# A change to a kernel

A Trainium2 kernel in Tile for eight cores. Each change is traced through the code before it is run; then its result is given, and at the end why.

## The inputs

From the reference program:

~~~python
kernel_name = 'mk_metaformer_d1_conv_nchw256_95ed28'
~~~

The reference program's inputs, by name, type and shape, before any split over the cores:

~~~text
x: bfloat16 [1, 256, 96, 96]
L0_conv_Wq: bfloat16 [256, 256]
L0_conv_bq: bfloat16 [256]
L0_conv_Wk: bfloat16 [256, 256]
L0_conv_bk: bfloat16 [256]
L0_conv_Wv: bfloat16 [256, 256]
L0_conv_bv: bfloat16 [256]
L0_ffn_attention_mask: bfloat16 [8, 1, 1, 4096]
L0_ffn_wr: bfloat16 [256, 1]
L0_ffn_br: bfloat16 [1]
L0_ffn_w1: bfloat16 [256, 1024]
L0_ffn_b1: bfloat16 [1024]
L0_ffn_w2: bfloat16 [1024, 256]
L0_ffn_b2: bfloat16 [256]
~~~

## The kernel

This version passes the check below.

~~~python
import contextlib
import numpy as np
import ml_dtypes
from concourse import mybir, bass
from concourse.libnrt import PhysicalAddress, get_fabric
from concourse.replica_groups import logical_to_physical_core_id
BF = mybir.dt.bfloat16
F32 = mybir.dt.float32
F16 = mybir.dt.float16
ALU = mybir.AluOpType
ACTF = mybir.ActivationFunctionType
AX = mybir.AxisListType
ET = mybir.EngineType
C, H, W = 256, 96, 96
NT = 1152
KSEL = 4607
NF = 23
def input_shard_spec():
    return {}
def _freqs():
    paired = [(0, 0), (0, 1), (1, 0), (1, 1), (1, -1)]
    single = [(-2, l) for l in (-2, -1, 0, 1)] + [(k, -2) for k in (-1, 0, 1)]
    return paired, single
def _bases():
    paired, single = _freqs()
    ana = np.zeros((8, 9, 128, NF), np.float64)
    syn = np.zeros((8, NF, 2, NT), np.float64)
    for r in range(8):
        rows = [4 * r + np.arange(4), 32 + 4 * r + np.arange(4), 64 + 2 * r + np.arange(2), 80 + 2 * r + np.arange(2)]
        h = np.repeat(np.concatenate(rows), 96)
        w = np.tile(np.arange(96), 12)
        j = 0
        for (k, l) in paired + single:
            th = 2 * np.pi * ((k * h + l * w) % 96) / 96.0
            cs, sn = np.cos(th), np.sin(th)
            is_single = (k, l) in single
            m = 1.0 if (is_single or (k, l) == (0, 0)) else 2.0
            ana[r, :, :, j] = cs.reshape(9, 128)
            syn[r, j, 0] = m * cs
            if is_single:
                syn[r, j, 1] = sn
            j += 1
            if (k, l) == (0, 0):
                continue
            ana[r, :, :, j] = sn.reshape(9, 128)
            syn[r, j, 0] = m * sn
            if is_single:
                syn[r, j, 1] = -cs
            j += 1
        assert j == NF
    b = ml_dtypes.bfloat16
    return ana.transpose(0, 2, 1, 3).astype(b).copy(), syn.astype(b).copy()
def _root_of(arm):
    base = arm.logical - arm.logical % 8
    z = PhysicalAddress.from_phys(logical_to_physical_core_id(base, arm.node_id_4), node_id=arm.node_id_4)
    mask = get_fabric().get_dma_mask(arm.pa.rid, int(arm.pa.se_id), z.rid, int(z.se_id))
    return z, mask
def kernel(tc, ins, outs):
    nc = tc.nc
    x, out = ins["x"], outs[0]
    pre, ffn = "L0_conv_", "L0_ffn_"
    v, a, g, pe = nc.vector, nc.scalar, nc.gpsimd, nc.tensor
    ana_np, syn_np = _bases()
    ana_d = nc.inline_tensor(ana_np, name="ana_basis")
    syn_d = nc.inline_tensor(syn_np, name="syn_basis")
    id_d = nc.inline_tensor(np.eye(128).astype(ml_dtypes.bfloat16), name="ident")
    pcol_d = nc.inline_tensor(np.arange(128, dtype=np.float32).reshape(128, 1).copy(), name="pcol")
    with (
        tc.sbuf_pool(name="sb", bufs=1) as sb,
        tc.sbuf_pool(name="wk", bufs=3) as wk,
        tc.psum_pool(name="psC", bufs=1) as psC,
        tc.tile_pool(name="dr", bufs=1, space=bass.MemoryType.DRAM) as dr,
        tc.manual_schedule(engines={ET.PE, ET.Activation, ET.DVE, ET.Pool, ET.SP}),
    ):
        stack = contextlib.ExitStack()
        upper = contextlib.ExitStack()
        psA = stack.enter_context(tc.psum_pool(name="psA", bufs=2))
        psB = upper.enter_context(tc.psum_pool(name="psB", bufs=3))
        def pA(name="pa"):
            return psA.tile([128, 2, 512], F32, name=name, tag="A")
        def fill(ap, n):
            for _ in range(n):
                pe.matmul(ap, ones[:], ones[:, 0:1].to_broadcast([128, ap.shape[-1]]), start=True, stop=True)
        def pB(shape, dt=F32, name="pb"):
            return psB.tile(shape, dt, name=name, tag="B")
        def pC(shape, dt=F32, name="pc"):
            return psC.tile(shape, dt, name=name, tag="C")
        def recip_b(dst, src):
            with nc.allow_low_precision(reason="the factor multiplies bf16 data"):
                v.reciprocal(dst, src)
        ident = sb.tile([128, 128], BF, name="ident")
        a.dma_start(out=ident[:], in_=id_d[:])
        wv_n = sb.tile([128, 2, 256], BF, name="wv_n")
        wq_n = sb.tile([128, 2, 256], BF, name="wq_n")
        ones = sb.tile([128, 128], BF, name="ones")
        v.memset(ones[:], 1.0)
        mcol = sb.tile([128, 1], BF, name="mcol")
        v.memset(mcol[:], 1.0 / 256)
        bq_p = sb.tile([1, 261], BF, name="bq_p")
        bq3 = sb.tile([128, 768], BF, name="bq3")
        g.memset(bq3[:], 0.0)
        g.memset(bq3[32:33, :], 1.0)
        fc = sb.tile([128, 128], BF, name="fc")
        g.memset(fc[:], 0.0)
        cmo = sb.tile([128, 128], BF, name="cmo")
        v.memset(cmo[:], -1.0 / 256)
        warm = sb.tile([128, 1], F32, name="warm")
        a.activation(warm[:], ones[:, 0:1], ACTF.Sqrt)
        xc = sb.tile([128, 2, 3, 384], BF, name="xc")
        xv = x[0].rearrange("(q p) (t h) w -> p q t (h w)", p=128, t=3)
        ana = sb.tile([128, 9, NF], BF, name="ana")
        syn = [sb.tile([128, 2, 3, 384], BF, name=f"syn{q}") for q in range(2)]
        v.memset(syn[0][:], 0.0)
        g.memset(syn[1][:], 0.0)
        for arm in tc.SwitchCoreId([ET.SP], n=128):
            r = arm.logical % 8
            for t in range(2):
                nc.sync.dma_start(out=xc[:, :, t, :], in_=xv[:, :, t, r * 384:(r + 1) * 384])
            for i in range(2):
                o0 = i * 1536 + r * 192
                nc.sync.dma_start(out=xc[:, :, 2, i * 192:(i + 1) * 192], in_=xv[:, :, 2, o0:o0 + 192])
        nc.sync.dma_start(out=wv_n[:], in_=ins[pre + "Wv"].rearrange("(q p) c -> p q c", p=128))
        nc.sync.dma_start(out=wq_n[:], in_=ins[pre + "Wq"].rearrange("(q p) c -> p q c", p=128))
        for arm in tc.SwitchCoreId([ET.SP], n=128):
            r = arm.logical % 8
            nc.sync.dma_start(out=ana[:], in_=ana_d[r])
            for q in range(2):
                nc.sync.dma_start(out=syn[q][q * NF:(q + 1) * NF], in_=syn_d[r].rearrange("p j (t f) -> p j t f", t=3))
        nc.sync.dma_start(out=bq_p[0:1, 3:259], in_=ins[pre + "bq"].rearrange("(o n) -> o n", o=1))
        rows = sb.tile([14, 128], BF, name="rows")
        nc.sync.dma_start(out=rows[0:8, :], in_=ins[ffn + "b1"].rearrange("(m p) -> m p", p=128))
        nc.sync.dma_start(out=rows[8:10, :], in_=ins[ffn + "b2"].rearrange("(m p) -> m p", p=128))
        nc.sync.dma_start(out=rows[10:12, :], in_=ins[ffn + "wr"].rearrange("(m p) o -> m (p o)", p=128))
        nc.sync.dma_start(out=rows[12:14, :], in_=ins[pre + "bv"].rearrange("(m p) -> m p", p=128))
        w1 = sb.tile([128, 2, 1024], BF, name="w1")
        nc.sync.dma_start(out=w1[:], in_=ins[ffn + "w1"].rearrange("(q p) n -> p q n", p=128))
        br_b = sb.tile([128, 1], BF, name="br_b")
        nc.sync.dma_start(out=br_b[:], in_=ins[ffn + "br"].rearrange("(o n) -> o n", o=1).to_broadcast([128, 1]))
        pcol = sb.tile([128, 1], F32, name="pcol")
        nc.sync.dma_start(out=pcol[:], in_=pcol_d[:])
        w2 = sb.tile([128, 8, 256], BF, name="w2")
        nc.sync.dma_start(out=w2[:], in_=ins[ffn + "w2"].rearrange("(m p) n -> p m n", p=128))
        mmall = sb.tile([128, 8, 2, 4], F32, name="mmall")
        fall = sb.tile([128, 8, 2, NF], F16, name="fall")
        call = [sb.tile([128, 8, 2 if i == 0 else 1], F32, name=f"call{i}") for i in range(3)]
        big = [sb.tile([128, 7, 384], BF, name=f"big{n}") for n in range(4)]
        big += [sb.tile([128, 8, 192], BF, name=f"big{n}") for n in range(4, 8)]
        with tc.collective(
            replica_groups=[list(range(8))],
            shared_outs=[mmall[:], fall[:], *[c_[:] for c_ in call], *[b_[:] for b_ in big]],
            sems=21,
        ) as cc:
            sems = cc.sems
            cmd = sb.tile([128, 128], BF, name="cmd")
            v.tensor_scalar(cmd[:], ident[:], -1.0 / 256, None, ALU.add)
            identh = sb.tile([128, 128], F16, name="identh")
            v.tensor_copy(identh[:], ident[:])
            fill(psA.tile([128, 512], F32, name="pwm", tag="A")[:], 6)
            def transposes(src):
                pt = psA.tile([128, 2, 256], BF, name="pt", tag="A")
                for qc in range(2):
                    for qo in range(2):
                        pe.transpose(pt[:, qc, qo * 128:(qo + 1) * 128], src[:, qo, qc * 128:(qc + 1) * 128], ident[:])
                return pt
            def filler(n):
                fill(psA.tile([128, 512], F32, name="pwm", tag="A")[:], n)
            wqt = sb.tile([128, 2, 261], BF, name="wqt")
            wvt = sb.tile([128, 2, 256], BF, name="wvt")
            wvc = sb.tile([128, 2, 256], BF, name="wvc")
            def center(dst, srcs, halves=(0, 1)):
                for qo in halves:
                    for qi in range(2):
                        pe.matmul(dst(qo), (cmd if qo == qi else cmo)[:], srcs(qi), start=(qi == 0), stop=(qi == 1))
            mm = sb.tile([128, 2, 4], F32, name="mm")
            aab = sb.tile([128, 2, 3, 384], F16, name="aab")
            st1 = sb.tile([128, 9, 2], F32, name="st1")
            m2 = sb.tile([128, 9], F32, name="m2")
            rstd1 = sb.tile([128, 9], BF, name="rstd1")
            rb = sb.tile([128, 3, 384], BF, name="rb")
            xn = sb.tile([128, 2, 3, 384], BF, name="xn")
            xsq = [wk.tile([128, 2, 384], BF, name="xsq") for _ in range(3)]
            ax0 = sb.tile([128, 2, 384], BF, name="ax0")
            ax12 = [sb.tile([128, 2, 384], BF, name=f"ax12{q}") for q in range(2)]
            pst = pC([128, 9, 2], name="pst")
            prb = [None] * 3
            xms = {}
            def xm_half(t, q):
                xms[t, q] = pB([128, 384], name="xm") if (t, q) in ((0, 1), (2, 1)) else psA.tile([128, 384], F32, name="xm", tag="A")
                center(lambda _: xms[t, q][:], lambda qi: xc[:, qi, t, :], (q,))
            def xm_abs(t, q):
                a.activation((ax0[:, q] if t == 0 else ax12[q][:, t - 1, :]), xms[t, q][:], ACTF.Abs)
            def sums(t):
                for j in range(3):
                    for k, s_ in enumerate((xc[:, :, t, :], xsq[t][:])):
                        for qi in range(2):
                            pe.matmul(pst[:, 3 * t + j, k:k + 1], s_[:, qi, j * 128:(j + 1) * 128], mcol[:], start=(qi == 0), stop=(qi == 1))
            def var(sl, i):
                if i == 0:
                    v.tensor_copy(st1[:, sl, 0], pst[:, sl, 0])
                elif i == 1:
                    v.tensor_tensor(m2[:, sl], st1[:, sl, 0], st1[:, sl, 0], ALU.mult)
                else:
                    v.scalar_tensor_tensor(m2[:, sl], pst[:, sl, 1], 1e-6, m2[:, sl], ALU.add, ALU.subtract)
            def inv_sqrt(dst, src):
                v.reciprocal(src, src)
                a.activation(dst, src, ACTF.Sqrt)
            def bcast(col, dst, idx):
                for n, i in enumerate(idx):
                    pe.transpose(dst[:, n * 128:(n + 1) * 128], col[:, i:i + 1].to_broadcast([128, 128]), ident[:])
            def rstd_rows(t):
                prb[t] = pB([128, 384], BF, name="prb")
                bcast(rstd1, prb[t], [3 * t + j for j in range(3)])
            def extremes(src, n, q, k):
                s_ = wk.tile([128, 768], F16, name="scr")
                dst = s_[:, 0:384] if len(src.shape) == 2 else s_[:].rearrange("p (t f) -> p t f", t=2)
                if k == 0:
                    v.tensor_scalar(dst, src, 1.0 / 255, 0.0, ALU.mult, ALU.max, accum_out=mm[:, n, q:q + 1])
                else:
                    v.tensor_scalar(dst, src, -1.0, -60000.0, ALU.mult, ALU.max, accum_out=mm[:, n, 2 + q:3 + q])
            def scaled0(q):
                v.tensor_tensor(aab[:, q, 0, :], ax0[:, q, :], prb0[:], ALU.mult)
            def scaled12(q):
                v.tensor_tensor(aab[:, q, 1:3, :], ax12[q][:], prb12[:], ALU.mult)
            vc = sb.tile([128, 2, 3, 384], BF, name="vc")
            def value(t, halves=(0, 1)):
                for qo in halves:
                    late = (t, qo) == (2, 1)
                    pv = pB([128, 384], name="pv")
                    for qi in range(2):
                        pe.matmul(pv[:], wvc[:, qi, qo * 128:(qo + 1) * 128], xn[:, qi, t, :], start=(qi == 0), stop=(qi == 1))
                    if late:
                        v.tensor_scalar(vc[:, qo, t, :], pv[:], cols[:, 12 + qo:13 + qo], None, ALU.add)
                    else:
                        a.activation(vc[:, qo, t, :], pv[:], ACTF.Identity, bias=cols[:, 12 + qo:13 + qo])
            w1c = sb.tile([128, 2, 1024], BF, name="w1c")
            s0_, s12 = slice(0, 3), slice(3, 9)
            v.tensor_tensor(xsq[0][:], xc[:, :, 0, :], xc[:, :, 0, :], ALU.mult)
            v.tensor_tensor(xsq[1][:], xc[:, :, 1, :], xc[:, :, 1, :], ALU.mult)
            xm_half(0, 0)
            xm_abs(0, 0)
            sums(0)
            xm_half(0, 1)
            for i in range(3):
                var(s0_, i)
            inv_sqrt(rstd1[:, s0_], m2[:, s0_])
            xm_abs(0, 1)
            v.tensor_tensor(xsq[2][:], xc[:, :, 2, :], xc[:, :, 2, :], ALU.mult)
            sums(1)
            xm_half(1, 0)
            xm_abs(1, 0)
            rstd_rows(0)
            prb0 = prb[0]
            sums(2)
            rstd_rows(0)
            a.copy(rb[:, 0, :], prb[0][:])
            xm_half(1, 1)
            xm_abs(1, 1)
            g.tensor_tensor(xn[:, :, 0, :], xc[:, :, 0, :], rb[:, 0:1, :].to_broadcast([128, 2, 384]), ALU.mult)
            scaled0(0)
            var(s12, 0)
            scaled0(1)
            var(s12, 1)
            extremes(aab[:, 0, 0, :], 0, 0, 0)
            var(s12, 2)
            inv_sqrt(rstd1[:, s12], m2[:, s12])
            for q in range(2):
                xm_half(2, q)
                xm_abs(2, q)
            extremes(aab[:, 0, 0, :], 0, 0, 1)
            extremes(aab[:, 1, 0, :], 0, 1, 0)
            extremes(aab[:, 1, 0, :], 0, 1, 1)
            def rows12():
                p_ = pB([128, 2, 384], BF, name="prb12")
                for t in range(2):
                    bcast(rstd1, p_[:, t, :], [3 * (t + 1) + j for j in range(3)])
                return p_
            prb12 = rows12()
            pt_v = transposes(wv_n)
            a.copy(wvt[:], pt_v[:])
            pw = psA.tile([128, 14], BF, name="pw", tag="A")
            pe.transpose(pw[:], rows[:], ident[0:14, 0:14])
            cols = sb.tile([128, 14], F32, name="cols")
            a.copy(cols[:], pw[:])
            prb12b = rows12()
            a.copy(rb[:, 1:3, :], prb12b[:])
            scaled12(0)
            pair = []
            for op in (ALU.max, ALU.min):
                pair.append(wk.tile([128, 384], F16, name="pair"))
                i16 = mybir.dt.int16
                g.tensor_tensor(pair[-1][:].bitcast(i16), aab[:, 0, 1, :].bitcast(i16), aab[:, 0, 2, :].bitcast(i16), op)
            scaled12(1)
            extremes(aab[:, 1, 1:3, :], 1, 1, 0)
            extremes(aab[:, 1, 1:3, :], 1, 1, 1)
            extremes(pair[0][:], 1, 0, 0)
            extremes(pair[1][:], 1, 0, 1)
            pv_ = psA.tile([128, 2, 256], F32, name="pvc", tag="A")
            center(lambda q: pv_[:, q, :], lambda q: wvt[:, q, :])
            a.copy(wvc[:], pv_[:])
            pt_q = transposes(wq_n)
            a.copy(wqt[:, :, 3:259], pt_q[:])
            value(0)
            pw1s = []
            for k in range(2):
                p1 = pA("pw1")
                center(lambda q: p1[:, q, :], lambda q: w1[:, q, k * 512:(k + 1) * 512])
                pw1s.append(p1)
            i0 = cc.remote_dma_broadcast_einops(mmall[:].rearrange("p r t k -> p r (t k)"), mm[:].rearrange("p t k -> p (t k)"), remote_sem=sems[0], repeat="R p f -> S p R f")
            cc.wait_inc(sems[0], i0, acquire=[mmall[:]])
            def normalised(t, e):
                e.tensor_tensor(xn[:, :, t, :], xc[:, :, t, :], rb[:, t:t + 1, :].to_broadcast([128, 2, 384]), ALU.mult)
            normalised(1, g)
            g.tensor_copy(bq_p[0:1, 0:3], bq_p[0:1, 256:259])
            g.tensor_copy(bq_p[0:1, 259:261], bq_p[0:1, 3:5])
            normalised(2, g)
            for t, o0 in enumerate((3, 0, 5)):
                g.tensor_copy(bq3[0:1, t * 256:(t + 1) * 256], bq_p[0:1, o0:o0 + 256])
            g.tensor_copy(wqt[:, :, 0:3], wqt[:, :, 256:259])
            g.tensor_copy(wqt[:, :, 259:261], wqt[:, :, 3:5])
            wrb = sb.tile([128, 2], BF, name="wrb")
            g.tensor_copy(wrb[:], cols[:, 10:12])
            mx = sb.tile([128, 4], F32, name="mx")
            v.tensor_reduce(mx[:], mmall[:].rearrange("p r t k -> p k (r t)"), axis=AX.X, op=ALU.max)
            sc = sb.tile([128, 2], F32, name="sc")
            bi = sb.tile([128, 2], F32, name="bi")
            den = sb.tile([128, 2], F32, name="den")
            v.scalar_tensor_tensor(den[:], mx[:, 2:4], 1.0 / 255, mx[:, 0:2], ALU.mult, ALU.add)
            v.reciprocal(sc[:], den[:])
            for q in range(2):
                v.tensor_scalar(bi[:, q:q + 1], mx[:, 2 + q:3 + q], sc[:, q:q + 1], 1024.5 + 1.0 / 4096, ALU.mult, ALU.add)
            qh = sb.tile([128, 2, 3, 384], F16, name="qh")
            qt = sb.tile([128, 9, 256], BF, name="qt")
            pq = [None] * 3
            def quant(t):
                for q in range(2):
                    if t == 2:
                        a.activation(qh[:, q, t, :], aab[:, q, t, :], ACTF.Identity, scale=sc[:, q:q + 1], bias=bi[:, q:q + 1])
                    else:
                        v.tensor_scalar(qh[:, q, t, :], aab[:, q, t, :], sc[:, q:q + 1], bi[:, q:q + 1], ALU.mult, ALU.add)
                pq[t] = pB([128, 3, 256], F16, name="pq")
                for q in range(2):
                    for j in range(3):
                        pe.transpose(pq[t][:, j, q * 128:(q + 1) * 128], qh[:, q, t, j * 128:(j + 1) * 128], identh[:])
            def unbias(t):
                v.tensor_scalar(qt[:, 3 * t:3 * t + 3, :], pq[t][:], -1025.0, None, ALU.add)
            def dft(t):
                for i in range(3 * t, 3 * t + 3):
                    for q in range(2):
                        pe.matmul(pf[:, q, 0:NF], qt[:, i, q * 128:(q + 1) * 128], ana[:, i, :], start=(i == 0), stop=(i == 8))
            for t in range(3):
                quant(t)
            for k in range(2):
                a.copy(w1c[:, :, k * 512:(k + 1) * 512], pw1s[k][:])
            pf = pA("pf")
            for t in range(3):
                unbias(t)
                dft(t)
            fl = sb.tile([128, 2, NF], F16, name="fl")
            v.tensor_scalar(fl[:], pf[:, :, 0:NF], 1.0 / 16, None, ALU.mult)
            i1 = cc.remote_dma_broadcast_einops(fall[:].rearrange("p r q f -> p r (q f)"), fl[:].rearrange("p q f -> p (q f)"), remote_sem=sems[1], repeat="R p f -> S p R f")
            cc.wait_inc(sems[1], i1, acquire=[fall[:]])
            value(1)
            value(2, (0,))
            pfa = pA("pfa")
            pfc = pfa[0:2 * NF, 0, 0:128]
            for r in range(8):
                pe.matmul(pfc, fall[:, r, :, :].rearrange("p q f -> p (q f)"), identh[:], start=(r == 0), stop=(r == 7))
            v.tensor_scalar(fc[0:2 * NF], pfc, 16.0 / (H * W), None, ALU.mult)
            value(2, (1,))
            fq = sb.tile([128, 2, 3, 384], BF, name="fq")
            x1 = sb.tile([128, 2, 3, 384], BF, name="x1")
            xs = sb.tile([128, 2, 3, 384], BF, name="xs")
            mk = sb.tile([128, 3, 8], BF, name="mk")
            mkx = sb.tile([128, 3, 17, 8], BF, name="mkx")
            v2 = sb.tile([128, 9], F32, name="v2")
            rm = sb.tile([128, 18], BF, name="rm")
            rstd2, mr2 = rm[:, 0:9], rm[:, 9:18]
            w16 = sb.tile([128, 9], F16, name="w16")
            sq, s2 = {}, {}
            def js(j):
                return slice(j * 128, (j + 1) * 128)
            upper.close()
            psQ = upper.enter_context(tc.psum_pool(name="psQ", bufs=1))
            psB = upper.enter_context(tc.psum_pool(name="psM", bufs=1))
            pris = {}
            def parts(j, q):
                if (j, q) == (2, 0):
                    pri = [pB([128, 384], name="pri0")[:], pC([128, 384], name="pri1")[:]]
                else:
                    p_ = pA("pri")
                    pri = [p_[:, k, 0:384] for k in range(2)]
                    pris[j, q] = p_
                for k in range(2):
                    pe.matmul(pri[k].rearrange("p (t f) -> p t f", t=3), fc[:], syn[q][:, k, :, js(j)], start=True, stop=True)
                if (j, q) == (2, 0):
                    pris[j, q] = pri
            def squares(j, q):
                sq[j, q] = wk.tile([128, 2, 384], BF, name="sq", bufs=4)
                if (j, q) == (1, 0):
                    ri = wk.tile([128, 2, 384], BF, name="ri", bufs=1)
                    v.tensor_copy(ri[:], pris[j, q][:, :, 0:384])
                    v.tensor_tensor(sq[j, q][:], ri[:], ri[:], ALU.mult)
                elif (j, q) == (2, 0):
                    for k in range(2):
                        a.activation(sq[j, q][:, k, :], pris[j, q][k], ACTF.Square)
                else:
                    a.activation(sq[j, q][:], pris[j, q][:, :, 0:384], ACTF.Square)
            def magnitude(j, q):
                pm = wk.tile([128, 384], BF, name="sqs", bufs=3)
                v.tensor_tensor(pm[:], sq[j, q][:, 0, :], sq[j, q][:, 1, :], ALU.add)
                a.activation(fq[:, q, :, js(j)], pm[:].rearrange("p (t f) -> p t f", t=3), ACTF.Sqrt)
            pQs = {}
            def query_tile(j):
                pQs[j] = (psA if j == 1 else psQ).tile([128, 2, 512], F32, name="pQ", tag="A" if j == 1 else "Q")[:].rearrange("p a b -> p (a b)")
            def query_bias(j):
                if j not in pQs:
                    query_tile(j)
                pe.matmul(pQs[j][:, 0:512], ones[:], bq3[:, 0:512], start=True, stop=False)
                pe.matmul(pQs[j][:, 512:768], ones[:], bq3[:, 512:768], start=True, stop=False)
            def project(j, q):
                for t in (0, 2, 1):
                    o0 = (3, 0, 5)[t]
                    pe.matmul(pQs[j][:, t * 256:(t + 1) * 256], fq[:, q, t, js(j)], wqt[:, q, o0:o0 + 256], start=False, stop=(q == 1 and t != 0))
            def top(j):
                v.tensor_reduce(mk[:, j, :], pQs[j][:, 0:768].rearrange("p (a b) -> p b a", b=8), axis=AX.X, op=ALU.max)
            def spread(j):
                dst, src = mkx[:, j], mk[:, j:j + 1, :].to_broadcast([128, 17, 8])
                if j == 1:
                    a.copy(dst, src)
                else:
                    v.tensor_copy(dst, src)
            vms = {}
            pms = {}
            def mask_t(j):
                pms[j] = (pB if j == 2 else pC)([128, 384], BF, name="pm")
                for t in range(3):
                    s0 = (0, 3, 6)[t]
                    pe.transpose(pms[j][:, js(t)], mkx[:, j].rearrange("p a b -> p (a b)")[:, s0:s0 + 128], ident[:])
            def first_a(j):
                vms[j] = wk.tile([128, 2, 3, 128], BF, name="vm")
                v.tensor_tensor(vms[j][:], vc[:, :, :, js(j)], pms[j][:].rearrange("p (o t f) -> p o t f", o=1, t=3).to_broadcast([128, 2, 3, 128]), ALU.mult)
            def add_x(e, j, qs):
                e.tensor_tensor(x1[:, qs, :, js(j)], vms[j][:, qs], xc[:, qs, :, js(j)], ALU.add)
            def square(e, j, qs):
                src = x1[:, qs, :, js(j)]
                if j not in s2:
                    s2[j] = wk.tile([128, 2, 3, 128], BF, name="s2")
                if e is a:
                    a.activation(s2[j][:, qs], src, ACTF.Square)
                else:
                    e.tensor_tensor(s2[j][:, qs], src, src, ALU.mult)
            both, q0, q1 = slice(0, 2), slice(0, 1), slice(1, 2)
            def filler2(n):
                if "Q" not in pQs:
                    pQs["Q"] = pA("pwm")
                fill(pQs["Q"][:, 0, :], n)
            def sums_k(j, k):
                for t in range(3):
                    for q in range(2):
                        src = s2[j][:, q, t, :] if k == 1 else x1[:, q, t, js(j)]
                        col = wrc[:, q:q + 1] if k == 2 else mcol[:]
                        dst = psk[k][:, 3 * t + j:3 * t + j + 1]
                        pe.matmul(dst, src, col, start=(q == 0), stop=(q == 1))
            parts(0, 0)
            parts(0, 1)
            query_bias(0)
            squares(0, 0)
            squares(0, 1)
            magnitude(0, 0)
            wsq = sb.tile([128, 2], BF, name="wsq")
            g.tensor_tensor(wsq[:], cols[:, 10:12], cols[:, 10:12], ALU.mult)
            pbd = pC([128, 4], name="pbd")
            for q in range(2):
                pe.matmul(pbd[:, 0:1], ones[:], wsq[:, q:q + 1], start=(q == 0), stop=(q == 1))
            center(lambda q: pbd[:, 1 + q:2 + q], lambda q: wrb[:, q:q + 1])
            nrm = sb.tile([128, 1], F32, name="nrm")
            a.activation(nrm[:], pbd[:, 0:1], ACTF.Sqrt)
            wrc = sb.tile([128, 2], BF, name="wrc")
            a.copy(wrc[:], pbd[:, 1:3])
            brf = sb.tile([128, 1], F32, name="brf")
            g.tensor_copy(brf[:], br_b[:])
            brn = sb.tile([128, 1], F32, name="brn")
            a.activation(brn[:], brf[:], ACTF.Abs)
            bound = sb.tile([128, 1], F32, name="bound")
            g.tensor_scalar(bound[:], nrm[:], 16.5, brn[:], ALU.mult, ALU.add)
            step = sb.tile([128, 3], F32, name="step")
            off = sb.tile([128, 4], F32, name="off")
            g.memset(off[:], 0.0)
            for i in range(3):
                g.tensor_scalar(step[:, i:i + 1], bound[:], 2.0 / 128 ** (i + 1), 1e-30, ALU.mult, ALU.add)
                g.tensor_tensor(off[:, i:i + 1], step[:, i:i + 1], pcol[:], ALU.mult)
            base = sb.tile([128, 1], F32, name="lo0")
            g.tensor_scalar(base[:], bound[:], -1.0, None, ALU.mult)
            thr = sb.tile([128, 1], F32, name="thr0")
            g.tensor_tensor(thr[:], base[:], off[:, 0:1], ALU.add)
            thrb = sb.tile([128, 1], F32, name="thrb")
            g.tensor_tensor(thrb[:], thr[:], brf[:], ALU.subtract)
            lom = sb.tile([128, 1], F32, name="lom0")
            g.tensor_tensor(lom[:], base[:], step[:, 0:1], ALU.subtract)
            bse = sb.tile([128, 1], F32, name="bse0")
            g.tensor_tensor(bse[:], lom[:], off[:, 1:2], ALU.add)
            st = {"lo": base, "thr": thr, "lom": lom, "bse": bse}
            magnitude(0, 1)
            parts(1, 0)
            parts(1, 1)
            squares(1, 0)
            squares(1, 1)
            parts(2, 0)
            project(0, 0)
            project(0, 1)
            squares(2, 0)
            magnitude(1, 0)
            parts(2, 1)
            query_bias(1)
            top(0)
            squares(2, 1)
            magnitude(1, 1)
            spread(0)
            magnitude(2, 0)
            project(1, 0)
            query_bias(2)
            magnitude(2, 1)
            mask_t(0)
            first_a(0)
            add_x(g, 0, both)
            project(1, 1)
            top(1)
            spread(1)
            project(2, 0)
            project(2, 1)
            top(2)
            spread(2)
            psf = pA("pst2")
            pst2 = psf[:, 0, 0:9]
            fill(psf[:, 1, :], 3)
            mask_t(1)
            square(a, 0, both)
            first_a(1)
            mask_t(2)
            first_a(2)
            add_x(g, 1, q0)
            add_x(v, 1, q1)
            add_x(v, 2, both)
            square(a, 1, q1)
            square(a, 1, q0)
            square(v, 2, both)
            psq = psQ.tile([128, 9], F32, name="psq", tag="Q")
            psr = pC([128, 9], name="psr")
            psk = (pst2, psq, psr)
            warm2 = sb.tile([128, 1], F32, name="warm2")
            st2 = sb.tile([128, 9], F32, name="st2")
            fill(psf[:, 1, :], 2)
            sums_k(0, 0)
            sums_k(0, 1)
            sums_k(0, 2)
            filler2(1)
            sums_k(1, 0)
            sums_k(1, 2)
            sums_k(2, 0)
            filler2(1)
            sums_k(1, 1)
            a.activation(v2[:], pst2, ACTF.Square)
            a.copy(st2[:], pst2)
            sums_k(2, 1)
            v.scalar_tensor_tensor(v2[:], psq[:], 1e-5, v2[:], ALU.add, ALU.subtract)
            sums_k(2, 2)
            filler2(2)
            inv_sqrt(rstd2, v2[:])
            a.activation(warm2[:], v2[:, 0:1], ACTF.Gelu_apprx_tanh)
            v.tensor_tensor(w16[:], psr[:], rstd2, ALU.mult)
            v.tensor_tensor(mr2, st2[:], rstd2, ALU.mult)
            wb = sb.tile([128, 3, 384], F16, name="wb")
            wsb = sb.tile([128, 3, 384], F32, name="wsb")
            rc = sb.tile([128, 2, 3, 384], BF, name="rc")
            x1s = sb.tile([128, 2, 3, 384], BF, name="x1s")
            upper.close()
            stack.close()
            psB = stack.enter_context(tc.psum_pool(name="psF", bufs=3))
            psY = stack.enter_context(tc.psum_pool(name="psY", bufs=4))
            bk = [psY.tile([128, 2, 384], F16 if n < 2 else BF, name=f"bk{n}", tag="Y") for n in range(3)]
            late = sb.tile([128, 4, 384], BF, name="late")
            def second(t, p_):
                if t == 0:
                    for q in range(2):
                        v.tensor_tensor(xs[:, q, t, :], x1[:, q, t, :], p_, ALU.mult)
                else:
                    v.tensor_tensor(xs[:, :, t, :], x1[:, :, t, :], p_.rearrange("p (o f) -> p o f", o=1).to_broadcast([128, 2, 384]), ALU.mult)
            def cols3(t):
                return [3 * t + j for j in range(3)]
            cnt0 = sb.tile([128, 2], F32, name="cnt0")
            def wrow():
                for t in range(3):
                    dst = wps(t)
                    for j in range(3):
                        pe.transpose(dst[:, js(j)], w16[:, 3 * t + j:3 * t + j + 1].to_broadcast([128, 128]), identh[:])
            def wps(t):
                return bk[0][:, t, :] if t < 2 else bk[1][:, 0, :]
            def wcount(k):
                scr2 = wk.tile([128, 1152], F16, name="scr2")
                src = bk[0][:].rearrange("p t f -> p (t f)") if k == 0 else wps(2)
                v.tensor_scalar(scr2[:, 0:768 - 384 * k], src, thrb[:], 0.0, ALU.is_ge, ALU.add, accum_out=cnt0[:, k:k + 1])
            def wcopy(k):
                if k == 0:
                    v.tensor_scalar(wb[:, 0:2, :], bk[0][:], brf[:], None, ALU.add)
                else:
                    v.tensor_scalar(wb[:, 2, :], wps(2), brf[:], None, ALU.add)
            def count(i):
                if i == 0:
                    cnt = cnt0
                else:
                    scr2 = wk.tile([128, 1152], F16, name="scr2")
                    cnt = sb.tile([128, 1], F32, name=f"cnt{i}")
                    v.tensor_scalar(scr2[:], wb[:].rearrange("p t f -> p (t f)"), st["thr"][:], 0.0, ALU.is_ge, ALU.add, accum_out=cnt[:])
                    narrow_lo(i - 1)
                ii = cc.remote_dma_broadcast_einops(call[i][:], cnt[:], remote_sem=sems[2 + i], repeat="R p f -> S p R f")
                cc.wait_inc(sems[2 + i], ii, acquire=[call[i][:]])
                if i == 0:
                    return
                if i == 1:
                    count_base(i)
            def count_base(i):
                st["lom"] = sb.tile([128, 1], F32, name=f"lom{i}")
                v.tensor_tensor(st["lom"][:], st["lo"][:], step[:, i:i + 1], ALU.subtract)
                st["bse"] = sb.tile([128, 1], F32, name=f"bse{i}")
                v.tensor_tensor(st["bse"][:], st["lom"][:], off[:, i + 1:i + 2], ALU.add)
            def narrow(i, between=None):
                tot = sb.tile([128, 1], F32, name=f"tot{i}")
                v.tensor_reduce(tot[:], call[i][:].rearrange("p r o -> p (r o)"), axis=AX.X, op=ALU.add)
                ind = sb.tile([128, 1], BF, name=f"ind{i}")
                v.tensor_scalar(ind[:], tot[:], float(KSEL), None, ALU.is_ge)
                pn = pC([128, 1], name="pn")
                pe.matmul(pn[:], ones[:], ind[:], start=True, stop=True)
                if between:
                    between()
                st["thr"] = sb.tile([128, 1], F32, name=f"thr{i + 1}")
                v.tensor_scalar(st["thr"][:], pn[:], step[:, i:i + 1], st["bse"][:], ALU.mult, ALU.add)
                st["pn"] = pn
            def narrow_lo(i):
                if i < 2:
                    pn = st["pn"]
                    st["lo"] = sb.tile([128, 1], F32, name=f"lo{i + 1}")
                    v.tensor_scalar(st["lo"][:], pn[:], step[:, i:i + 1], st["lom"][:], ALU.mult, ALU.add)
            def resid_a(t):
                (v if t == 2 else g).tensor_tensor(x1s[:, :, t, :], x1[:, :, t, :], xs[:, :, t, :], ALU.add)
            def resid_b(t):
                (g if t == 0 else v).tensor_tensor(rc[:, :, t, :], x1s[:, :, t, :], late[:, 1 + t:2 + t, :].to_broadcast([128, 2, 384]), ALU.subtract)
            ov = out[0].rearrange("(q p) h w -> p q (h w)", p=128)
            ywl = {}
            ybl = {}
            def biased(t, q):
                ybl[t, q] = wk.tile([128, 384], BF, name="yb")
                a.activation(ybl[t, q][:], yl[t, q][:], ACTF.Identity, bias=cols[:, 8 + q:9 + q])
            def before(t, q):
                ywl[t, q] = wk.tile([128, 384], BF, name="ywp")
                v.tensor_tensor(ywl[t, q][:], ybl[t, q][:], wb[:, t, :], ALU.mult)
            pieces = []
            def finish(t, q):
                yw = wk.tile([128, 384], BF, name="yw")
                if (t, q) in ywl:
                    v.scalar_tensor_tensor(yw[:], wb[:, t, :], st["thr"][:], ywl[t, q][:], ALU.is_ge, ALU.mult)
                else:
                    v.scalar_tensor_tensor(yw[:], yl[t, q][:], cols[:, 8 + q:9 + q], wsb[:, t, :], ALU.add, ALU.mult)
                res = sb.tile([128, 384], BF, name=f"res{t}{q}")
                v.tensor_tensor(res[:], yw[:], rc[:, q, t, :], ALU.add)
                n = 2 * t + q
                slots = [[(32 * i, 32 * i + 32, (5, 6, 7, 8)[i], 0) for i in range(4)], [(32 * i, 32 * i + 32, (9, 18, 19, 20)[i], 0) for i in range(4)], [(0, 64, 10, 0), (64, 128, 16, 0)], [(0, 64, 11, 0), (64, 128, 17, 0)]][n]
                o0 = t * 3072
                stores = [(ov[:, q, o0:o0 + 384], res[:])]
                for p0, p1, *_ in slots:
                    stores.append((ov[p0:p1, q, o0 + 384:o0 + 3072], big[n][p0:p1].rearrange("p r f -> p (r f)")))
                pieces.append((n, res, slots, stores))
            def halves(i):
                return slice(i * 192, (i + 1) * 192)
            def finish2(i, q):
                n = 4 + 2 * i + q
                yw = wk.tile([128, 192], BF, name="yw2")
                v.scalar_tensor_tensor(yw[:], yl[2, i, q][:], cols[:, 8 + q:9 + q], wsb[:, 2, halves(i)], ALU.add, ALU.mult)
                v.tensor_tensor(big[n][:, 0, :], yw[:], rc[:, q, 2, halves(i)], ALU.add)
                o0 = 6144 + i * 1536
                stores = [(ov[:, q, o0:o0 + 1536], big[n][:].rearrange("p r f -> p (r f)"))]
                pieces.append((n, big[n][:, 0, :], [(0, 128, 8 + n, 1)], stores))
            def select(t):
                v.scalar_tensor_tensor(wsb[:, t, :], wb[:, t, :], st["thr"][:], wb[:, t, :], ALU.is_ge, ALU.mult)
            prb2 = pB([128, 384], BF, name="prb2")
            bcast(rstd2, prb2, cols3(0))
            second(0, prb2[:])
            wrow()
            rowb = sb.tile([12, 128], BF, name="rowb")
            rowd = dr.tile([12, 128], BF, name="rowd")
            wcount(0)
            wcount(1)
            wcopy(0)
            wcopy(1)
            count(0)
            resid_a(0)
            def rows_late():
                prow = pC([12, 128], BF, name="prow")
                pe.transpose(prow[:], rm[:, 6:18], ident[:])
                a.copy(rowb[:], prow[:])
                nc.sync.dma_start(out=rowd[:], in_=rowb[:])
                nc.sync.dma_start(out=late[:].rearrange("p k f -> p (k f)"), in_=rowd[:].flatten().rearrange("(o n) -> o n", o=1).to_broadcast([128, 1536]))
                bcast(rstd2, bk[2][:, 0, :], cols3(1))
            hooks = {
                (0, 2): rows_late,
                (0, 3.5): lambda: (narrow(0), count(1), second(1, bk[2][:, 0, :]), resid_a(1)),
                (0, 7.75): lambda: (narrow(1), count(2), resid_b(0)),
                (1, 2): lambda: (narrow(2, lambda: before(0, 1)), finish(0, 0), finish(0, 1), second(2, late[:, 0, :]), select(1)),
                (1, 8): lambda: resid_b(1),
                (2, 3): lambda: (finish(1, 0), finish(1, 1)),
                (2, 4): lambda: (resid_a(2), select(2), resid_b(2)),
            }
            hsl, yl = {}, {}
            def up(t, m):
                if m == 0:
                    hsl[t] = sb.tile([128, 8, 384], BF, name="hs", tag="hs", bufs=2)
                ph = pB([128, 384], name="ph")
                for q in range(2):
                    pe.matmul(ph[:], w1c[:, q, m * 128:(m + 1) * 128], xs[:, q, t, :], start=(q == 0), stop=(q == 1))
                a.activation(hsl[t][:, m, :], ph[:], ACTF.Gelu_apprx_tanh, bias=cols[:, m:m + 1])
            def down(t, m, q):
                if m == 0:
                    yl[t, q] = psY.tile([128, 384], F32, name="y", tag="Y")
                pe.matmul(yl[t, q][:], w2[:, m, q * 128:(q + 1) * 128], hsl[t][:, m, :], start=(m == 0), stop=(m == 7))
            def at(t, m):
                if (t, m) in hooks:
                    hooks[t, m]()
            hs2 = sb.tile([128, 8, 384], BF, name="hs2")
            LAG = 3
            steps = [(i, m) for i in range(2) for m in range(8)]
            def up2(n):
                i, m = steps[n]
                if i == 0:
                    at(2, m)
                ph = pB([128, 192], name="ph2")
                for q in range(2):
                    pe.matmul(ph[:], w1c[:, q, m * 128:(m + 1) * 128], xs[:, q, 2, halves(i)], start=(q == 0), stop=(q == 1))
                a.activation(hs2[:, m, halves(i)], ph[:], ACTF.Gelu_apprx_tanh, bias=cols[:, m:m + 1])
            for t in range(2):
                for m in range(8):
                    at(t, m)
                    up(t, m)
                    at(t, m + 0.5)
                    if m >= 2:
                        down(t, m - 2, 0)
                    at(t, m + 0.75)
                    if m >= 6:
                        down(t, m - 6, 1)
                at(t, 8)
                for n, (m, q) in enumerate(((2, 1), (6, 0), (3, 1), (7, 0), (4, 1), (5, 1), (6, 1), (7, 1)) if t else ((2, 1), (3, 1), (6, 0), (4, 1), (7, 0), (5, 1), (6, 1), (7, 1))):
                    down(t, m, q)
                    if not t and n == 4:
                        biased(0, 0)
                        count_base(2)
                        before(0, 0)
                    if not t and n == 7:
                        biased(0, 1)
                    if t and n in (3, 5, 6):
                        up2((3, 5, 6).index(n))
            def down2(i, m, q):
                if m == 0:
                    yl[2, i, q] = psY.tile([128, 192], F32, name="y2", tag="Y")
                pe.matmul(yl[2, i, q][:], w2[:, m, q * 128:(q + 1) * 128], hs2[:, m, halves(i)], start=(m == 0), stop=(m == 7))
                if m == 7:
                    finish2(i, q)
            for n in range(3, 11):
                up2(n)
                down2(0, n - LAG, 0)
            for n in range(11, 15):
                for m in range(2):
                    down2(0, 2 * (n - 11) + m, 1)
                up2(n)
            up2(15)
            for q in range(2):
                for m in range(8):
                    down2(1, m, q)
            for arm in tc.SwitchCoreId([ET.Pool], n=128):
                z, mask = _root_of(arm)
                r = arm.logical % 8
                for n, src, slots, _ in pieces:
                    for p0, p1, k, s1 in slots:
                        if r == 0:
                            cc.wait_inc(sems[k], 80, acquire=[big[n][p0:p1, s1:, :]])
                        else:
                            cc.remote_dma(big[n][p0:p1, r - 1 + s1, :], src[p0:p1], remote_sem=sems[k], pid=z.pnc, routing_id=z.rid, dma_engine_mask=mask)
            for arm in tc.SwitchCoreId([ET.SP], n=128):
                if arm.logical % 8 == 0:
                    todo = [s_ for *_, stores in pieces for s_ in stores]
                    todo.insert(12, todo.pop(13))
                    todo.insert(1, todo.pop(5))
                    for o_, i_ in todo:
                        nc.sync.dma_start(out=o_, in_=i_)
            stack.close()
~~~

## The check

Each version is built for the chip and then run in the instruction-level simulator with its race detector on. The run must end, and the outputs must be finite and agree with the reference within bounds. A version can fail by a data race, a semaphore race, a deadlock, NaN or inf, wrong values, a read of memory that it has not written, or a refusal by the build. The simulator fills memory that was never written with NaN and refuses most reads of bytes that still belong to an earlier tile. Tile gives a tile its slot at its first write; tiles of one tag take their slots in the order in which the code first writes them, while other ready work may be reordered; a deadlock over slots is found when the kernel is built. The race detector takes semaphore waits and drains, with what follows from them, as order. Queue order serves between TensorE's matmuls and transposes, except in the row-tile case below; on another engine it does not order a compute instruction's write after an earlier compute instruction's read, whatever the distance. It also counts as data races, when nothing orders them, two engines on one PSUM bank and 32-partition quadrant, reads included; two matmuls from different row tiles of one tiling mode into one bank and quadrant; and two Pool instructions in which different Q7 cores both read or both write the same 16 partitions, the cores being counted from each operand's start partition. A wait on an engine's compute instruction covers its earlier compute instructions. Most reads of SBUF or PSUM bytes last written under another tensor's name are refused, padding included.

## Change 1, to the kernel above

~~~diff
--- before.py
+++ after.py
@@ -148,7 +148,7 @@
         with tc.collective(
             replica_groups=[list(range(8))],
             shared_outs=[mmall[:], fall[:], *[c_[:] for c_ in call], *[b_[:] for b_ in big]],
-            sems=21,
+            sems=16,
         ) as cc:
             sems = cc.sems
             cmd = sb.tile([128, 128], BF, name="cmd")
@@ -663,7 +663,7 @@
                 res = sb.tile([128, 384], BF, name=f"res{t}{q}")
                 v.tensor_tensor(res[:], yw[:], rc[:, q, t, :], ALU.add)
                 n = 2 * t + q
-                slots = [[(32 * i, 32 * i + 32, (5, 6, 7, 8)[i], 0) for i in range(4)], [(32 * i, 32 * i + 32, (9, 18, 19, 20)[i], 0) for i in range(4)], [(0, 64, 10, 0), (64, 128, 16, 0)], [(0, 64, 11, 0), (64, 128, 17, 0)]][n]
+                slots = [[(32 * i, 32 * i + 32, (5, 6, 7, 8)[i], 0) for i in range(4)], [(32 * i, 32 * i + 32, (9, 2, 3, 4)[i], 0) for i in range(4)], [(0, 64, 10, 0), (64, 128, 0, 0)], [(0, 64, 11, 0), (64, 128, 1, 0)]][n]
                 o0 = t * 3072
                 stores = [(ov[:, q, o0:o0 + 384], res[:])]
                 for p0, p1, *_ in slots:
~~~

### Trace

1. Two hunks.
   - Hunk 1: `sems=21` becomes `sems=16`, so the valid indices are 0..15.
   - Hunk 2: in `finish`, the row of `slots` for n=1 changes its semaphores from (9, 18, 19, 20) to (9, 2, 3, 4). The second half of n=2 goes from 16 to 0, and the second half of n=3 from 17 to 1. Partition ranges, `big` buffers, shapes, stores and pool tags do not move.

2. Are all indices in range? The broadcasts use `sems[0]`, `sems[1]` and `sems[2 + i]` for i=0,1,2, so 0..4. n=0 uses 5, 6, 7, 8. n=1 uses 9, 2, 3, 4. n=2 uses 10 and 0. n=3 uses 11 and 1. `finish2` uses `8 + n` with n=4..7, so 12..15. The largest is 15, and 16 semaphores cover it. Within the gather every index appears once. Indices 0..4 are now each shared between a broadcast and a gather slot.

3. Who increments and waits on a shared index? In the broadcast phase all eight cores send to all eight, and each core runs `cc.wait_inc(sems[k], ii, ...)`. In the gather phase the seven cores with r != 0 run `cc.remote_dma(..., remote_sem=sems[k], ...)` toward the root. Only r == 0 waits, with `cc.wait_inc(sems[k], 80, acquire=[big[n][p0:p1, s1:, :]])`. So only the root's copies of semaphores 0..4 see both kinds of increment. The question for each is whether a peer's gather increment can reach the root before the root has passed its broadcast wait.

4. Index 0, n=2, partitions 64..128. The root's first wait acquires `mmall`. From it come `mx`, `sc`, `quant`, `fl`, and then the root's send of `fall`. A peer reaches `finish(1, 0)` only after consuming the root's `fall` and counts, so its gather increment follows the root's wait on index 0. That one is ordered by data.

5. Index 1, n=3. The root waits for `fall`, then `fc`, `parts`, the projection, `w16` and `wcount` lead to its `count(0)` broadcast. A peer needs that count in `narrow(0)` before any `finish`. Ordered as well.

6. Index 2, n=1, partitions 32..64. The root's wait covers `call[0]`. `narrow(0)` reduces `call[0]` into `thr1`, and `count(1)` sends a count computed with `st["thr"]`. A peer's `narrow(1)` needs the root's entry in `call[1]`, hence the root has already passed index 2.

7. Index 3, partitions 64..96. The root's wait covers `call[1]`. Its `narrow(1)` yields `thr2`, and the root sends `cnt2` in `count(2)`. A peer's `finish(0, 1)` comes after its `narrow(2)`, which reads all eight entries of `call[2]`, the root's included. That closes index 3 the same way.

8. Index 4, partitions 96..128. Here the root's wait covers `call[2]`, the last exchange. Does a peer's gather send imply that the root has passed this wait? Take root 0, a fast peer 1 and a slow path from core 5 to the root. Core 1 receives `cnt2` from all eight cores, passes its own wait on `sems[4]`, and runs `narrow(2)` and then `finish(0, 1)`. It learns that the root *sent* `cnt2`, not that the root *received* everyone's. The root sends nothing after `count(2)` that a peer waits for before the gather.

9. Following it on: core 1's Pool then issues the piece for n=1 with `remote_sem=sems[4]`. On the root, that raises the semaphore on which the wait for `call[2]` may still stand, short of core 5's share. The wait can be met by the piece's increments in place of core 5's. The Trainium skill's DMA page says of two DMAs in flight on one semaphore that a wait can pass before the earlier has landed because the later one's completions fill the count; this is that pattern across cores. Other Pool sends ahead of it on core 1 (the n=0 pieces and the n=1 pieces on indices 9, 2 and 3) delay it, but wait for nothing more from the root.

10. Consequence if it strikes: `narrow(2)` on the root reads an incomplete `call[2]`. The later wait of 80 on index 4 would still count to the same total, so no hang follows from this alone.

11. Other places. Destination bytes `big[1][96:128]` still have one sender per slot, and the root's SP stores still follow the Pool waits. No SBUF or PSUM allocation changes.

12. Ranking. Indices 0..3 are separated by a later all-to-all exchange; index 4 is not. Different increments can meet the root's `call[2]` wait, and the missing order exists on every schedule, so a checker of semaphore order should report it even when timing is kind. The stale read of `call[2]` would come second. Forecast: a semaphore race on `sems[4]`.

Verdict before the run: it fails with a semaphore race (chance of passing: 5 in 100).

### Result

The version failed with a semaphore race.

~~~text
concourse.bass_interp.WorkerRaceCondition: Worker process crashed during simulation: 1 (exit code 1)
Worker 1 raised bass_rust.SemaphoreRace: DVE (I-8831) waits for semaphore $105 collective_4_88 >= 16, which can be met by core 7 (I-1737) (incremented it to 2), core 4 (I-1737) (incremented it to 4), core 3 (I-1737) (incremented it to 6), core 1 (I-1737) (incremented it to 8), core 5 (I-1737) (incremented it to 10), core 6 (I-1737) (incremented it to 12), core 0 (I-1737) (incremented it to 14), core 2 (I-1737) (incremented it to 16) and also by core 2 (I-2058) (incremented it to 88), core 6 (I-1962) (incremented it to 96): on hardware the wait may pass after either.
~~~

## Trying a fix

Steps 8 and 9 found it: `collective_4_88` is `sems[4]`. The eight I-1737 increments reach the broadcast's 16; I-2058 (to 88) and I-1962 (to 96) are gather sends. A repair must free index 4; joining partitions 64..128 under index 3 does, and keeps `sems=16`.

~~~diff
--- before.py
+++ after.py
@@ -664,5 +664,5 @@
                 v.tensor_tensor(res[:], yw[:], rc[:, q, t, :], ALU.add)
                 n = 2 * t + q
-                slots = [[(32 * i, 32 * i + 32, (5, 6, 7, 8)[i], 0) for i in range(4)], [(32 * i, 32 * i + 32, (9, 2, 3, 4)[i], 0) for i in range(4)], [(0, 64, 10, 0), (64, 128, 0, 0)], [(0, 64, 11, 0), (64, 128, 1, 0)]][n]
+                slots = [[(32 * i, 32 * i + 32, (5, 6, 7, 8)[i], 0) for i in range(4)], [(0, 32, 9, 0), (32, 64, 2, 0), (64, 128, 3, 0)], [(0, 64, 10, 0), (64, 128, 0, 0)], [(0, 64, 11, 0), (64, 128, 1, 0)]][n]
                 o0 = t * 3072
                 stores = [(ov[:, q, o0:o0 + 384], res[:])]
@@ -786,5 +786,5 @@
                 if arm.logical % 8 == 0:
                     todo = [s_ for *_, stores in pieces for s_ in stores]
-                    todo.insert(12, todo.pop(13))
+                    todo.insert(11, todo.pop(12))
                     todo.insert(1, todo.pop(5))
                     for o_, i_ in todo:
~~~

Index 4 then carries only the `call[2]` broadcast. Index 3 gains its gather counts only after peers have used the root's `cnt2`, which follows the root's wait for `call[1]`. The joined send has the 64-partition form of n=2, so 80 should still fit. One store fewer shifts the list by one, which the second edit follows. The risk is a hidden race on indices 0..3; their data chains make it small. Chance of passing: 90 in 100.

The patched version was refused by the build.

~~~text
(TensorTensor: I-1217)Source Kernel "test_kernel:timed_kernel"File "kernel.py",line 291 [ERROR] [NCC_EBIR039] Integer operation max with dtype int16 not supported on Pool engine - This operation/dtype combination is not supported on Pool engine. Bitwise ops (and, or, xor, not) are only supported on DVE for 32-bit integers. abs_value_int is a unary op and not valid for TensorTensor.
~~~

### A second try, on top of the first

The first patch is not named by this message, but a refused build does not show its run, so the cure of `sems[4]` is not yet confirmed. The message concerns another place: TensorTensor I-1217, line 291, integer max of int16 on Pool. The only printed match is the `g.tensor_tensor` in the loop over `(ALU.max, ALU.min)`, whose three operands are bitcast to `i16`. Neither change 1 nor the first patch touched it. The operands are really F16: `aab` holds an absolute value times a reciprocal root, so none is negative, and F16 order equals the order of the bit patterns. A repair has to take both rounds of the loop off integer Pool arithmetic. F16 max and min on `v` select the same elements exactly, with no dependence on which ops Pool supports.

~~~diff
--- before.py
+++ after.py
@@ -288,6 +288,5 @@
             for op in (ALU.max, ALU.min):
                 pair.append(wk.tile([128, 384], F16, name="pair"))
-                i16 = mybir.dt.int16
-                g.tensor_tensor(pair[-1][:].bitcast(i16), aab[:, 0, 1, :].bitcast(i16), aab[:, 0, 2, :].bitcast(i16), op)
+                v.tensor_tensor(pair[-1][:], aab[:, 0, 1, :], aab[:, 0, 2, :], op)
             scaled12(1)
             extremes(aab[:, 1, 1:3, :], 1, 1, 0)
~~~

The refused operation is gone for max and min alike, and the other printed Pool arithmetic is on float dtypes. `pair` keeps its shape, dtype and first-write order, its inputs come from `scaled12(0)` on the same engine, and its readers are `extremes` on that engine, for which Tile supplies the waits. Values stay exact. What remains is a second build refusal or a race on a shared index that the build stopped short of showing. Chance of passing: 87 in 100.

The patched version passed the check.

The pass confirms the two patches together; no chip run was made. The first cures the race: index 4 now serves only `call[2]`, with `sems=16` kept. "A repair must free index 4" is too strong: ordering the sends after the root's wait, or after the arrival at the root of all the counts that this wait needs, would also do. The first patch gives up separate arrival of partitions 64..96 and 96..128; the second moves max and min from Pool to DVE. No run tested the moved store position alone.

## Why change 1 failed

The rule that decides the case comes from the check and the code: increments of a second use must be ordered after the receiver's wait for the first, or after the increments that this wait counts. Core 5's share at the root orders nothing on core 1, so here neither order exists. The wait is made by the first reader of `call[2]`, the `v.tensor_reduce` in `narrow(2)`, since `cc.wait_inc` only declares a count. Before the change, `(9, 18, 19, 20)` kept the gather off index 4, so nothing else could meet that wait.

The second fault is a build rule, taken from its message: Pool has no int16 max. The same lines stand in the kernel that passed before the change, so neither change 1 nor the first patch wrote them, and the runs do not show why they were refused only then.

On a chip the root could also be harmed: a gather increment can stand in for a late count, leaving `call[2]` stale and the threshold wrong. The message says the wait may pass after either, and the Trainium skill's DMA page describes this filling of a shared count. No chip run shows it.

The trace in hindsight. The forecast was right, and steps 8 and 9 decided it.

Step 11 is false in "the root's SP stores still follow the Pool waits": `cc.wait_inc` executes nothing on Pool here, and the SP stores themselves wait through `acquire`.

The first result reports one wait only. The patched version passed while indices 0 to 3 were still shared, 3 now with a gather piece of 64 partitions, which agrees with the ordering in steps 4 to 7. The trace did not consider the int16 operations on Pool, which the change left alone.

To carry over. When a later transfer reuses a collective's semaphore, check that every sender's later increment depends on the receiver having passed the earlier wait, or on every increment which that wait counts having reached the receiver; proof that the receiver sent its own share is not enough, and the last exchange has no successor to supply it.
